# Scan phase: first-column seeding of the recurrence input batched on VectorE and placed by ScalarE, plus a weight-load wait on TensorE

A Trainium2 kernel in raw Bass, reviewed for correctness before it was run.

## The reference

~~~python
import numpy as np
import jax
import jax.numpy as jnp
def _softmax(x, axis=-1):
    return jax.nn.softmax(x, axis=axis)
def _gelu(x):
    return jax.nn.gelu(x, approximate=True)
def _silu(x):
    return jax.nn.silu(x)
def _sigmoid(x):
    return jax.nn.sigmoid(x)
def _layernorm(x, axis=-1, eps=1e-5):
    m = jnp.mean(x, axis=axis, keepdims=True)
    v = jnp.var(x, axis=axis, keepdims=True)
    return (x - m) / jnp.sqrt(v + eps)
def _scatter_add(tgt, idx, src, axis=0):
    return tgt.at[idx].add(src)
def _segment_sum(src, seg, n):
    return jax.ops.segment_sum(src, seg, n)
kernel_name = 'mk_conv_preact_d2_conv_nchw512_1294a0'
def setup_inputs(seed: int = 0):
    np.random.seed(seed)
    _w = jnp.asarray
    def _rec_inputs():
        import jax
        import jax.numpy as jnp
        _gk = jax.random.key(seed)
        x = -0.0002928 + 1 * jax.random.normal(jax.random.fold_in(_gk, 1), (2, 512, 64, 64), jnp.float32)
        return x
    x = _rec_inputs()
    def _L0_conv_setup():
        import jax, jax.numpy as jnp
        import numpy as np
        DIM = 512
        D_STATE = 16
        D_CONV = 4
        D_INNER = 1024
        DT_RANK = 32
        EPS = 1e-05
        def _selective_scan(u, delta, A, Bm, Cm, D_skip):
            def step(h, inp):
                u_t, d_t, b_t, c_t = inp
                dA = jnp.exp(d_t[..., None] * A)
                dBu = (d_t * u_t)[..., None] * b_t[:, None, :]
                h = dA * h + dBu
                y = jnp.einsum('bdn,bn->bd', h, c_t)
                return (h, y)
            B, L, d = u.shape
            h0 = jnp.zeros((B, d, A.shape[1]), u.dtype)
            xs = (u.transpose(1, 0, 2), delta.transpose(1, 0, 2), Bm.transpose(1, 0, 2), Cm.transpose(1, 0, 2))
            _, ys = jax.lax.scan(step, h0, xs)
            y = ys.transpose(1, 0, 2)
            return y + u * D_skip
        def _mamba_layer(x, ln_w, ln_b, in_proj_w, conv_w, conv_b, x_proj_w, dt_proj_w, dt_proj_b, A_log, D_skip, out_proj_w):
            B, C = x.shape[:2]
            img_dims = x.shape[2:]
            xf = x.reshape(B, C, -1).transpose(0, 2, 1)
            mu = jnp.mean(xf, -1, keepdims=True)
            var = jnp.mean(jnp.square(xf - mu), -1, keepdims=True)
            xn = (xf - mu) * jax.lax.rsqrt(var + EPS) * ln_w + ln_b
            xz = xn @ in_proj_w.T
            xin, z = jnp.split(xz, 2, axis=-1)
            xc = xin.transpose(0, 2, 1)
            w = conv_w[:, None, :]
            xc = jax.lax.conv_general_dilated(xc, w, window_strides=(1,), padding=[(D_CONV - 1, 0)], feature_group_count=D_INNER, dimension_numbers=('NCH', 'OIH', 'NCH'))
            xc = jax.nn.silu(xc + conv_b[None, :, None])
            xs = xc.transpose(0, 2, 1)
            x_dbl = xs @ x_proj_w.T
            dt = x_dbl[..., :DT_RANK]
            Bm = x_dbl[..., DT_RANK:DT_RANK + D_STATE]
            Cm = x_dbl[..., DT_RANK + D_STATE:]
            delta = jax.nn.softplus(dt @ dt_proj_w.T + dt_proj_b)
            A = -jnp.exp(A_log)
            y = _selective_scan(xs, delta, A, Bm, Cm, D_skip)
            y = y * jax.nn.silu(z)
            out = y @ out_proj_w.T
            return out.transpose(0, 2, 1).reshape(B, C, *img_dims)
        key = jax.random.key(seed)
        ks = jax.random.split(key, 8)
        s = 0.02
        x = jax.random.normal(ks[0], (2, DIM, 64, 64), jnp.float32)
        in_proj_w = jax.random.normal(ks[1], (2 * D_INNER, DIM), jnp.float32) * s
        conv_w = jax.random.normal(ks[2], (D_INNER, D_CONV), jnp.float32) * 0.25
        conv_b = jnp.zeros((D_INNER,), jnp.float32)
        x_proj_w = jax.random.normal(ks[3], (DT_RANK + 2 * D_STATE, D_INNER), jnp.float32) * s
        dt_proj_w = jax.random.normal(ks[4], (D_INNER, DT_RANK), jnp.float32) * DT_RANK ** (-0.5)
        dt_proj_b = jnp.full((D_INNER,), -4.0, jnp.float32)
        A_log = jnp.log(jnp.broadcast_to(jnp.arange(1, D_STATE + 1, dtype=jnp.float32), (D_INNER, D_STATE)))
        D_skip = jnp.ones((D_INNER,), jnp.float32)
        out_proj_w = jax.random.normal(ks[5], (DIM, D_INNER), jnp.float32) * s
        ln_w = jnp.ones((DIM,), jnp.float32)
        ln_b = jnp.zeros((DIM,), jnp.float32)
        return {'x': x, 'ln_w': ln_w, 'ln_b': ln_b, 'in_proj_w': in_proj_w, 'conv_w': conv_w, 'conv_b': conv_b, 'x_proj_w': x_proj_w, 'dt_proj_w': dt_proj_w, 'dt_proj_b': dt_proj_b, 'A_log': A_log, 'D_skip': D_skip, 'out_proj_w': out_proj_w}
    _L0_conv_all = _L0_conv_setup()
    _L0_conv_in = {k: v for k, v in _L0_conv_all.items() if k in ('ln_w', 'ln_b', 'in_proj_w', 'conv_w', 'conv_b', 'x_proj_w', 'dt_proj_w', 'dt_proj_b', 'A_log', 'D_skip', 'out_proj_w', )}
    del _L0_conv_all
    def _L1_conv_setup():
        import jax, jax.numpy as jnp
        import numpy as np
        MOVING_AVG_RATE = 0.999
        EPS_NORM = 1e-12
        EPS_MEAN = 1e-06
        def _l2norm(a):
            n = jnp.linalg.norm(a, axis=1, keepdims=True)
            return a / jnp.maximum(n, EPS_NORM)
        key = jax.random.key(seed)
        k1, k2 = jax.random.split(key)
        x = jax.random.normal(k1, (8, 512, 64, 64), dtype=jnp.float32)
        m = jax.random.normal(k2, (1024, 512), dtype=jnp.float32)
        return {'x': x, 'm': m}
    _L1_conv_all = _L1_conv_setup()
    _L1_conv_in = {k: v for k, v in _L1_conv_all.items() if k in ('m', )}
    del _L1_conv_all
    return {
        "x": x,
        "L0_conv_ln_w": _L0_conv_in["ln_w"],
        "L0_conv_ln_b": _L0_conv_in["ln_b"],
        "L0_conv_in_proj_w": _L0_conv_in["in_proj_w"],
        "L0_conv_conv_w": _L0_conv_in["conv_w"],
        "L0_conv_conv_b": _L0_conv_in["conv_b"],
        "L0_conv_x_proj_w": _L0_conv_in["x_proj_w"],
        "L0_conv_dt_proj_w": _L0_conv_in["dt_proj_w"],
        "L0_conv_dt_proj_b": _L0_conv_in["dt_proj_b"],
        "L0_conv_A_log": _L0_conv_in["A_log"],
        "L0_conv_D_skip": _L0_conv_in["D_skip"],
        "L0_conv_out_proj_w": _L0_conv_in["out_proj_w"],
        "L1_conv_m": _L1_conv_in["m"],
    }
def reference(x, L0_conv_ln_w, L0_conv_ln_b, L0_conv_in_proj_w, L0_conv_conv_w, L0_conv_conv_b, L0_conv_x_proj_w, L0_conv_dt_proj_w, L0_conv_dt_proj_b, L0_conv_A_log, L0_conv_D_skip, L0_conv_out_proj_w, L1_conv_m):
    import jax
    import jax.numpy as jnp
    def _L0_conv_ref(x, ln_w, ln_b, in_proj_w, conv_w, conv_b, x_proj_w, dt_proj_w, dt_proj_b, A_log, D_skip, out_proj_w):
        import jax, jax.numpy as jnp
        import numpy as np
        DIM = 512
        D_STATE = 16
        D_CONV = 4
        D_INNER = 1024
        DT_RANK = 32
        EPS = 1e-05
        def _selective_scan(u, delta, A, Bm, Cm, D_skip):
            def step(h, inp):
                u_t, d_t, b_t, c_t = inp
                dA = jnp.exp(d_t[..., None] * A)
                dBu = (d_t * u_t)[..., None] * b_t[:, None, :]
                h = dA * h + dBu
                y = jnp.einsum('bdn,bn->bd', h, c_t)
                return (h, y)
            B, L, d = u.shape
            h0 = jnp.zeros((B, d, A.shape[1]), u.dtype)
            xs = (u.transpose(1, 0, 2), delta.transpose(1, 0, 2), Bm.transpose(1, 0, 2), Cm.transpose(1, 0, 2))
            _, ys = jax.lax.scan(step, h0, xs)
            y = ys.transpose(1, 0, 2)
            return y + u * D_skip
        def _mamba_layer(x, ln_w, ln_b, in_proj_w, conv_w, conv_b, x_proj_w, dt_proj_w, dt_proj_b, A_log, D_skip, out_proj_w):
            B, C = x.shape[:2]
            img_dims = x.shape[2:]
            xf = x.reshape(B, C, -1).transpose(0, 2, 1)
            mu = jnp.mean(xf, -1, keepdims=True)
            var = jnp.mean(jnp.square(xf - mu), -1, keepdims=True)
            xn = (xf - mu) * jax.lax.rsqrt(var + EPS) * ln_w + ln_b
            xz = xn @ in_proj_w.T
            xin, z = jnp.split(xz, 2, axis=-1)
            xc = xin.transpose(0, 2, 1)
            w = conv_w[:, None, :]
            xc = jax.lax.conv_general_dilated(xc, w, window_strides=(1,), padding=[(D_CONV - 1, 0)], feature_group_count=D_INNER, dimension_numbers=('NCH', 'OIH', 'NCH'))
            xc = jax.nn.silu(xc + conv_b[None, :, None])
            xs = xc.transpose(0, 2, 1)
            x_dbl = xs @ x_proj_w.T
            dt = x_dbl[..., :DT_RANK]
            Bm = x_dbl[..., DT_RANK:DT_RANK + D_STATE]
            Cm = x_dbl[..., DT_RANK + D_STATE:]
            delta = jax.nn.softplus(dt @ dt_proj_w.T + dt_proj_b)
            A = -jnp.exp(A_log)
            y = _selective_scan(xs, delta, A, Bm, Cm, D_skip)
            y = y * jax.nn.silu(z)
            out = y @ out_proj_w.T
            return out.transpose(0, 2, 1).reshape(B, C, *img_dims)
        return _mamba_layer(x, ln_w, ln_b, in_proj_w, conv_w, conv_b, x_proj_w, dt_proj_w, dt_proj_b, A_log, D_skip, out_proj_w)
    def _L1_conv_ref(x, m):
        import jax, jax.numpy as jnp
        import numpy as np
        MOVING_AVG_RATE = 0.999
        EPS_NORM = 1e-12
        EPS_MEAN = 1e-06
        def _l2norm(a):
            n = jnp.linalg.norm(a, axis=1, keepdims=True)
            return a / jnp.maximum(n, EPS_NORM)
        b, c, h, w = x.shape
        k = m.shape[0]
        xf = jnp.transpose(x, (0, 2, 3, 1)).reshape(-1, c)
        xn = _l2norm(xf)
        mn = _l2norm(m)
        score = xn @ mn.T
        idx = jnp.argmax(score, axis=1)
        counts = jax.ops.segment_sum(jnp.ones(xf.shape[0], dtype=xf.dtype), idx, num_segments=k)
        esum = jax.ops.segment_sum(xf, idx, num_segments=k)
        emean = esum / (counts[:, None] + EPS_MEAN)
        new_m = m * MOVING_AVG_RATE + emean * (1.0 - MOVING_AVG_RATE)
        soft = jax.nn.softmax(score, axis=1)
        out = soft @ new_m
        return jnp.transpose(out.reshape(b, h, w, c), (0, 3, 1, 2))
    def _gn(v, G=32, eps=1e-5):
        B_, C_, H_, W_ = v.shape
        g = v.reshape(B_, G, C_ // G, H_, W_)
        m = jnp.mean(g, axis=(2, 3, 4), keepdims=True)
        s = jnp.var(g, axis=(2, 3, 4), keepdims=True)
        return ((g - m) / jnp.sqrt(s + eps)).reshape(v.shape)
    def _ln_c(v, eps=1e-6):
        m = jnp.mean(v, axis=1, keepdims=True)
        s = jnp.var(v, axis=1, keepdims=True)
        return (v - m) / jnp.sqrt(s + eps)
    def _ln_t(v, eps=1e-5):
        m = jnp.mean(v, axis=-1, keepdims=True)
        s = jnp.var(v, axis=-1, keepdims=True)
        return (v - m) / jnp.sqrt(s + eps)
    def _to_tokens(v):
        B_, C_, H_, W_ = v.shape
        return v.reshape(B_, C_, H_ * W_).transpose(0, 2, 1)
    def _from_tokens(t, like):
        B_, C_, H_, W_ = like.shape
        return t.transpose(0, 2, 1).reshape(B_, C_, H_, W_)
    x = x + _L0_conv_ref(_gn(x), L0_conv_ln_w, L0_conv_ln_b, L0_conv_in_proj_w, L0_conv_conv_w, L0_conv_conv_b, L0_conv_x_proj_w, L0_conv_dt_proj_w, L0_conv_dt_proj_b, L0_conv_A_log, L0_conv_D_skip, L0_conv_out_proj_w)
    x = x + _L1_conv_ref(_gn(x), L1_conv_m)
    return x
_drawn_inputs = setup_inputs
def setup_inputs(seed=0):
    import zlib
    import numpy as np
    out = dict(_drawn_inputs(seed))
    spreads = {'L0_conv_ln_w': (1.0, 0.6),
     'L0_conv_ln_b': (0.0, 0.8),
     'L0_conv_conv_b': (0.0, 0.8),
     'L0_conv_dt_proj_b': (-4.0, 0.6),
     'L0_conv_D_skip': (1.0, 0.6)}
    factors = {'L0_conv_conv_w': 2.739,
     'L0_conv_x_proj_w': 8.0,
     'L0_conv_dt_proj_w': 8.0,
     'L0_conv_A_log': 8.0}
    for name, (base, spread) in spreads.items():
        noise = np.random.default_rng([zlib.crc32(name.encode()), seed]).standard_normal(out[name].shape)
        drawn = base * np.exp(spread * noise) if base else spread * noise
        out[name] = jnp.asarray(drawn.astype(out[name].dtype))
    for name, factor in factors.items():
        out[name] = (out[name] * factor).astype(out[name].dtype)
    return out
~~~

## The kernel before

This version passed the check below.

Parts that the change does not touch are left out, as marked.

~~~python
from contextlib import ExitStack
import concourse.bass as bass
from concourse import mybir
F32 = mybir.dt.float32
F32R = mybir.dt.float32r
U32 = mybir.dt.uint32
ALU = mybir.AluOpType
ACT = mybir.ActivationFunctionType
AXX = mybir.AxisListType.X
P = 128
NB = 2
L = 64 * 64
T = 512
NJ = L // T
NG = NB * NJ
DIM = 512
KC = DIM // P
DI = 1024
KD = DI // P
NS = 16
RANK = 32
TAPS = 4
HIST = TAPS - 1
KM = 1024
KK = KM // P
GN_EPS = 1e-5
LN_EPS = 1e-5
NORM_EPS = 1e-12
MEAN_EPS = 1e-6
RATE = 0.999
DELTA, DU, U, Z = range(4)
class Place:
    def __init__(self, nc, ctx, tag):
        self.nc, self.ctx, self.tag = nc, ctx, tag
    def sb(self, name, shape, dt=F32):
        return self.ctx.enter_context(self.nc.sbuf_tensor(f"{self.tag}_{name}", shape, dt))
    def ps(self, name, shape, dt=F32):
        return self.ctx.enter_context(self.nc.psum_tensor(f"{self.tag}_{name}", shape, dt))
    def sem(self, name):
        return self.ctx.enter_context(self.nc.semaphore(f"{self.tag}_{name}"))
# ... lines 41 to 44 left out
def group_params(nc, tag, keep, stats, scale, shift):
    n = NB * KC
    with ExitStack() as ctx:
# ... lines 48 to 60 left out
        def _(dve):
# ... lines 62 to 68 left out
            dve.wait_ge(step, n + 2)
            nc.vector.tensor_tensor(dev[:], dev[:], dev[:], ALU.mult).then_inc(step, 1)
            dve.wait_ge(step, n + 3)
            nc.vector.tensor_tensor(spread[:], dev[:], mv[:, :, 1], ALU.add).then_inc(step, 1)
            dve.wait_ge(std_done, 1)
            nc.vector.reciprocal(scale[:], std[:]).then_inc(step, 1)
            dve.wait_ge(step, n + 5)
            nc.vector.scalar_tensor_tensor(shift[:], ps[:, 0, 0:n], -1.0, scale[:], ALU.mult, ALU.mult).then_inc(step, 1)
            dve.wait_ge(step, n + 6)
        @block.tensor
# ... lines 79 to 87 left out
def setup(nc, keep, d):
    with ExitStack() as ctx:
# ... lines 90 to 92 left out
        lnb = w.sb("lnb", [P, KC])
        alog = w.sb("alog", [P, KD * NS])
        xt = w.sb("xt", [P, 4, L])
        bias_ps = w.ps("bias_ps", [P, T])
# ... lines 97 to 124 left out
        def _(act):
# ... lines 126 to 129 left out
            for k in range(KC):
                nc.scalar.activation(keep.w_in[0][:, k, :], wf[:, k, :], ACT.Copy, scale=lnw[:, k:k + 1]).then_inc(high, 1)
            act.wait_ge(consts, 16 * n_const)
            nc.scalar.activation(alog[:], alog[:], ACT.Exp).then_inc(exp_done, 1)
# ... lines 134 to 143 left out
        def _(dve):
# ... lines 145 to 148 left out
            for k in range(KC):
                dve.wait_ge(high, k + 1)
                nc.vector.scalar_tensor_tensor(keep.w_in[1][:, k, :], wf[:, k, :], lnw[:, k:k + 1],
                                               keep.w_in[0][:, k, :].bitcast(F32), ALU.mult, ALU.subtract).then_inc(rest, 1)
            with dve.Fori(0, NB * KC // 4) as i:
                for s in range(4):
# ... lines 155 to 160 left out
            dve.wait_ge(exp_done, 1)
            nc.vector.tensor_scalar(keep.neg_a[:], alog[:], -1.0, None, ALU.mult).then_inc(rest, 1)
            dve.wait_ge(rest, KC + 2)
            dve.wait_ge(eps_set, 2)
def front(nc, keep, d):
    with ExitStack() as ctx:
        w = Place(nc, ctx, "fr")
        RING = 6
# ... lines 169 to 229 left out
        NQ = 2 * KD + KD
        def chunks(eng, prologue, main, peeled=1):
            prologue()
            for b in range(NB):
                with eng.Fori(0, NJ - peeled) as j:
                    main(b, j, lambda n: (b, j + n))
                for j in range(NJ - peeled, NJ):
                    main(b, j, lambda n: divmod(b * NJ + j + n, NJ) if b * NJ + j + n < NG else None)
        @block.sync
        def _(sp):
# ... lines 240 to 245 left out
            def main(b, j, after):
# ... lines 247 to 255 left out
                sp.wait_ge(s_du, KD * g + KD + KD)
                sp.dma_start(d.spill[g][:, :, DU, :], du[:]).then_inc(st_du, 16)
                sp.dma_start(d.spill[g][:, :, DELTA, :], delta[:]).then_inc(st_dl, 16)
            for s in (st_u, st_z, st_bc, st_dl, st_du):
# ... lines 260 to 264 left out
        def _(pool):
            def main(b, j, after):
# ... lines 267 to 274 left out
                for m in range(KD):
                    n = KD * g + m
                    pool.wait_ge(s_rc, n + 3)
                    nc.gpsimd.tensor_tensor(delta[:, m, :], delta[:, m, :], du[:, m, :], ALU.add).then_inc(s_dl, 1)
                    pool.wait_ge(s_dl, n + 1 + KD)
                    nc.gpsimd.tensor_tensor(du[:, m, :], u[:, m, :], delta[:, m, :], ALU.mult).then_inc(s_du, 1)
            pool.sem_inc(s_rc, 2)
            pool.sem_inc(s_dl, KD)
# ... lines 283 to 285 left out
        def _(act):
# ... lines 287 to 313 left out
            def main(b, j, after):
# ... lines 315 to 318 left out
                for m in range(KD):
# ... lines 320 to 327 left out
                    nc.scalar.activation(z[:, m, :], mm[:, (q + 1) % RING, :], ACT.Silu,
                                         bias=keep.b_in[:, KD + m:KD + m + 1]).then_inc(s_ev, 1)
                    if m == 2 and after(1):
                        norm_v(after(1)[0], g + 1)
                    if m == 5 and after(1):
                        square(g + 1, g)
                silu_u(g, KD - 1)
                if after(1):
                    root(g + 1)
                act.wait_ge(s_xd, g + 1)
                nc.scalar.activation(dt[0:RANK, :], xd_ps[0:RANK, :], ACT.Copy).then_inc(s_dt, 1)
                act.wait_ge(st_bc, 16 * g + 16)
                nc.scalar.activation(bc[RANK:64, :], xd_ps[RANK:64, :], ACT.Copy).then_inc(s_bc, 1)
                if after(1):
                    act.wait_ge(s_var, g + 3)
# ... lines 343 to 364 left out
        def _(pe):
# ... lines 366 to 382 left out
            def main(b, j, after):
# ... lines 384 to 386 left out
                for q in range(2 * KD):
                    if q == 11 and after(1):
                        mean(g + 1)
                    bank_free(g, q)
# ... lines 391 to 413 left out
        def _(dve):
# ... lines 415 to 421 left out
            def add_blocks(t, n):
                nc.vector.tensor_tensor(half[:], t[:, 0:2, :], t[:, 2:4, :], ALU.add).then_inc(s_half, 1)
                dve.wait_ge(s_half, n + 1)
                nc.vector.tensor_tensor(half[:, 0, :], half[:, 0, :], half[:, 1, :], ALU.add).then_inc(s_pre, 1)
            def add_values(g):
                dve.wait_ge(s_v, g + 1)
# ... lines 428 to 435 left out
            def normalise(g):
                dve.wait_ge(s_sd, g + 1)
                nc.vector.reciprocal(rs[:], sd[:]).then_inc(s_rs, 1)
                dve.wait_ge(s_rs, g + 2)
                nc.vector.tensor_tensor(v[:], v[:], over_blocks(rs), ALU.mult).then_inc(s_xn, 1)
            def split(g):
                dve.wait_ge(s_xn, g + 1)
# ... lines 443 to 453 left out
            def conv(g, m):
# ... lines 455 to 462 left out
                nc.vector.tensor_scalar(acc[:, slot, :], xr[:, slot, 0:T], keep.conv_w[:, m, 0:1],
                                        keep.conv_b[:, m:m + 1], ALU.mult, ALU.add).then_inc(s_cs, 1)
                nc.vector.tensor_copy(hist[:, m, :], xr[:, slot, T:T + HIST]).then_inc(s_cs, 1)
                for i in range(1, TAPS):
                    dve.wait_ge(s_cs, base + 2 + (i if i > 1 else 0))
                    last = nc.vector.scalar_tensor_tensor(acc[:, slot, :], xr[:, slot, i:i + T], keep.conv_w[:, m, i:i + 1],
                                                          acc[:, slot, :], ALU.mult, ALU.add)
                    last.then_inc(s_cs if i < TAPS - 1 else s_cv, 1)
            def rounding_error(g, m):
                n = KD * g + m
                slot = m % 2
                dve.wait_ge(s_e, n + 1)
                dve.wait_ge(s_rc, n + 1)
                nc.vector.tensor_scalar(u1[:, slot, :], e[:, m, :], 1.0, None, ALU.add).then_inc(s_u1, 1)
                dve.wait_ge(s_u1, n + 1)
                nc.vector.scalar_tensor_tensor(u1[:, slot, :], u1[:, slot, :], 1.0, e[:, m, :], ALU.subtract,
                                               ALU.subtract).then_inc(s_c, 1)
            def main(b, j, after):
                g = b * NJ + j
                for m in range(KD):
                    conv(g, m)
                    if m == 3 and after(1):
                        add_values(g + 1)
                    if m == 4 and after(1):
                        centre(g + 1)
                    if m == 6 and after(1):
                        add_squares(g + 1)
                if after(1):
                    normalise(g + 1)
                    split(g + 1)
                for m in range(KD):
                    rounding_error(g, m)
                if after(1) and after(1)[0] != b:
                    dve.wait_ge(s_cs, 5 * KD * (g + 1) + 1)
                    nc.vector.memset(hist[:], 0.0).then_inc(s_zero, 1)
                    dve.wait_ge(s_zero, b + 2)
            chunks(dve, prologue, main)
def scan(nc, keep, d):
    NQ = NS // 4
    NC = KD * NQ
    with ExitStack() as ctx:
        w = Place(nc, ctx, "sc")
        b_all = w.sb("b_all", [P, NS, T])
        c_all = w.sb("c_all", [P, NS, T])
        blk = w.sb("blk", [P, 4, 4, T])
        da = w.sb("da", [P, 2, 4, T])
        dbu = w.sb("dbu", [P, 2, 4, T])
        h = w.sb("h", [P, NQ, 4, T])
        state = w.sb("state", [P, KD, NS])
        e0 = w.sb("e0", [P, 2, NS])
        carry = w.sb("carry", [P, 2, NS])
        yg = w.sb("yg", [P, 2, T])
        w_out = w.sb("w_out", [P, KD, DIM])
        skip = w.sb("skip", [P, KD, P])
        x_res = w.sb("x_res", [P, KC, T])
        y_ps = w.ps("y_ps", [P, 2, T])
        o_ps = w.ps("o_ps", [P, KC, T])
        s_w = w.sem("w_out_loaded")
        s_skip = w.sem("skip_made")
        s_b = [w.sem(f"b_loaded{q}") for q in range(NQ)]
        s_c = [w.sem(f"c_loaded{q}") for q in range(NQ)]
        s_blk = [w.sem(f"block_loaded{i}") for i in range(4)]
        s_x = w.sem("x_loaded")
        s_zero = w.sem("state_zeroed")
        s_gap = w.sem("decay_gap_zeroed")
        s_da = w.sem("da_done")
        s_dbu = w.sem("dbu_done")
        s_h = w.sem("h_done")
        s_st = w.sem("state_kept")
        s_e0 = w.sem("e0_done")
        s_car = w.sem("carry_done")
        s_first = w.sem("first_column_done")
        s_hc = w.sem("hc_done")
        s_acc = w.sem("hc_summed")
        s_y = w.sem("y_done")
        s_yg = w.sem("gated")
        s_op = w.sem("projected")
        s_res = w.sem("x1_done")
        s_sum = w.sem("x1_summed")
        st_x1 = w.sem("x1_stored")
        block = ctx.enter_context(nc.Block())
        x_view = d.x.rearrange("b (k p) (j r) w -> b j p k (r w)", p=P, j=NJ)
        def chunks(eng, body, before=None):
            for b in range(NB):
                if before:
                    before(b)
                body(b, 0, b * NJ, (b - 1, NJ - 1) if b else None)
                with eng.Fori(1, NJ) as j:
                    body(b, j, b * NJ + j, (b, j - 1))
        @block.sync
        def _(sp):
            sp.sem_inc(st_x1, 16)
            def block_in(g, i):
                sp.wait_ge(s_yg, KD * g + i + 1)
                sp.dma_start(blk[:, i % 4], d.spill[g][:, i]).then_inc(s_blk[i % 4], 16)
            def rows_in(g, t, s_t, read, at, q):
                for s in read:
                    sp.wait_ge(s, NC * g + q + 1)
                src = d.bc[g][at + 4 * q:at + 4 * q + 4, :].rearrange("(a n) t -> a n t", a=1)
                sp.dma_start(t[:, 4 * q:4 * q + 4, :], src.broadcast_to([P, 4, T])).then_inc(s_t[q], 16)
            def first_loads(g):
                block_in(g, 0)
                block_in(g, 1)
                for q in range(NQ + 1):
                    if q < NQ:
                        rows_in(g, b_all, s_b, (s_dbu, s_first), 0, q)
                    if q > 0:
                        rows_in(g, c_all, s_c, (s_hc,), NS, q - 1)
                    if q == 1:
                        block_in(g, 2)
            def store(g):
                sp.wait_ge(s_res, KC * g + 2 * KC)
                sp.dma_start(d.x1[g], x_res[:]).then_inc(st_x1, 16)
            def body(b, j, before, more):
                g = b * NJ + j
                for i in range(3, KD):
                    block_in(g, i)
                    if i == 4 and before:
                        store(g - 1)
                    if i == 5:
                        sp.wait_ge(st_x1, 16 * g + 16)
                        sp.dma_start(x_res[:], x_view[b, j]).then_inc(s_x, 16)
                if more:
                    first_loads(g + 1)
            first_loads(0)
            sp.dma_start(w_out[:], d.w_out).then_inc(s_w, 16)
            for b in range(NB):
                body(b, 0, b > 0, True)
                with sp.Fori(1, NJ - 1) as j:
                    body(b, j, True, True)
                body(b, NJ - 1, True, b < NB - 1)
            store(NG - 1)
            sp.wait_ge(st_x1, 16 * NG + 16)
        @block.gpsimd
        def _(pool):
            pool.sem_inc(s_dbu, NQ)
            def body(b, j, g, past):
                for i in range(KD):
                    pool.wait_ge(s_blk[i % 4], 32 * g + 16 * (i // 4) + 16)
                    for q in range(NQ):
                        n = NC * g + NQ * i + q
                        if i == 0:
                            pool.wait_ge(s_b[q], 16 * g + 16)
                        pool.wait_ge(s_h, n + 1)
                        du = blk[:, i % 4, DU:DU + 1, 1:].broadcast_to([P, 4, T - 1])
                        nc.gpsimd.tensor_tensor(dbu[:, q % 2, :, 1:], b_all[:, 4 * q:4 * q + 4, 1:], du,
                                                ALU.mult).then_inc(s_dbu, 1)
            chunks(pool, body)
        @block.scalar
        def _(act):
            def keep_state(k):
                i, q = divmod(k, NQ)
                nc.scalar.activation(state[:, i, 4 * q:4 * q + 4], h[:, k % NQ, :, T - 1], ACT.Copy).then_inc(s_st, 1)
            def first_decay(g, i):
                act.wait_ge(s_blk[i % 4], 32 * g + 16 * (i // 4) + 16)
                act.wait_ge(s_car, KD * g + i + 1)
                nc.scalar.activation(e0[:, i % 2, :], keep.neg_a[:, i * NS:(i + 1) * NS], ACT.Exp,
                                     scale=blk[:, i % 4, DELTA, 0:1]).then_inc(s_e0, 1)
            def x1_out(g, m):
                act.wait_ge(s_op, KC * (KD * g + KD - 1) + m + 1 + 2 * KC)
                nc.scalar.activation(x_res[:, m, :], o_ps[:, m, :], ACT.Copy).then_inc(s_sum, 1)
            def body(b, j, g, past):
                first_decay(g, 0)
                for k in range(NC):
                    i, q = divmod(k, NQ)
                    act.wait_ge(s_h, NC * g + k + 1)
                    if k >= 2:
                        keep_state(k - 2)
                    elif past:
                        keep_state(NC - 2 + k)
                    for r in range(4):
                        c = i * NS + 4 * q + r
                        last = nc.scalar.activation(da[:, k % 2, r, 1:], blk[:, i % 4, DELTA, 1:], ACT.Exp,
                                                    scale=keep.neg_a[:, c:c + 1])
                    last.then_inc(s_da, 1)
                    if 6 <= k < 6 + KC and past:
                        x1_out(g - 1, k - 6)
                    if q == 0 and i < KD - 1:
                        first_decay(g, i + 1)
            act.sem_inc(s_st, NQ)
            act.sem_inc(s_sum, KC)
            chunks(act, body)
            for k in (NC - 2, NC - 1):
                act.wait_ge(s_h, NC * (NG - 1) + k + 3)
                keep_state(k)
            for m in range(KC):
                x1_out(NG - 1, m)
        @block.tensor
        def _(pe):
            pe.sem_inc(s_acc, NQ)
            pe.sem_inc(s_op, 2 * KC)
            pe.wait_ge(s_skip, KD)
            def project(g, i, m):
                pe.wait_ge(s_w, 16)
                if m == 0:
                    pe.wait_ge(s_yg, KD * g + i + 5)
                if i == 0:
                    pe.wait_ge(s_sum, KC * g + m + 1)
                if i == KD - 1:
                    if m == 0:
                        pe.wait_ge(s_x, 16 * g + 16)
                    nc.tensor.matmul(o_ps[:, m, :], keep.ident[:], x_res[:, m, :], start=False, stop=False)
                nc.tensor.matmul(o_ps[:, m, :], w_out[:, i, m * P:(m + 1) * P], yg[:, i % 2, :],
                                 start=(i == 0), stop=(i == KD - 1)).then_inc(s_op, 1)
            def body(b, j, g, past):
                for k in range(NC):
                    i, q = divmod(k, NQ)
                    n = KD * g + i
                    if q == 0:
                        pe.wait_ge(s_blk[i % 4], 32 * g + 16 * (i // 4) + 16)
                        pe.wait_ge(s_yg, n + 3)
                        nc.tensor.matmul(y_ps[:, i % 2, :], skip[:, i, :], blk[:, i % 4, U, :], start=True, stop=False)
                    pe.wait_ge(s_hc, NC * g + k + 1 + NQ)
                    for r in range(4):
                        last = nc.tensor.matmul(y_ps[:, i % 2, :], keep.ident[:], h[:, q, r, :],
                                                start=False, stop=(q == NQ - 1 and r == 3))
                    last.then_inc(s_acc, 1)
                    late, m = divmod(k - 7, KC)
                    if late >= 0:
                        project(g, late, m)
                    elif past:
                        project(g - 1, KD + late, m)
            chunks(pe, body)
            for k in range(NC, NC + 7):
                project(NG - 1, *divmod(k - 7, KC))
        @block.vector
        def _(dve):
            for i in range(KD):
                nc.vector.tensor_scalar(skip[:, i, :], keep.ident[:], keep.dskip[:, i:i + 1], None,
                                        ALU.mult).then_inc(s_skip, 1)
            dve.sem_inc(s_h, 2)
            dve.sem_inc(s_car, 2)
            dve.sem_inc(s_first, NQ)
            nc.vector.memset(da[:, :, :, 0], 0.0).then_inc(s_gap, 1)
            dve.wait_ge(s_gap, 1)
            dve.sem_inc(s_hc, NQ)
            dve.sem_inc(s_yg, 4)
            dve.sem_inc(s_res, KC)
            def before(b):
                dve.wait_ge(s_st, b * NJ * NC + NQ)
                dve.wait_ge(s_car, KD * NJ * b + 2)
                nc.vector.memset(state[:], 0.0).then_inc(s_zero, 1)
                dve.wait_ge(s_zero, b + 1)
            def gate(g, i):
                n = KD * g + i
                dve.wait_ge(s_acc, NC * g + NQ * i + NQ + NQ)
                dve.wait_ge(s_op, KC * n + KC)
                nc.vector.tensor_tensor(yg[:, i % 2, :], y_ps[:, i % 2, :], blk[:, i % 4, Z, :],
                                        ALU.mult).then_inc(s_yg, 1)
            def statistics(g, b, j, m):
                dve.wait_ge(s_sum, KC * g + m + 1 + KC)
                nc.vector.bn_stats(keep.stats[:, b * KC + m, j, :], x_res[:, m, :]).then_inc(s_res, 1)
            def body(b, j, g, past):
                def carry_in(i):
                    dve.wait_ge(s_e0, KD * g + i + 1)
                    nc.vector.tensor_tensor(carry[:, i % 2, :], e0[:, i % 2, :], state[:, i, :], ALU.mult).then_inc(s_car, 1)
                def first_column(k):
                    i, q = divmod(k, NQ)
                    n = NC * g + k
                    dve.wait_ge(s_h, n + 1)
                    dve.wait_ge(s_car, KD * g + i + 3)
                    if i == 0:
                        dve.wait_ge(s_b[q], 16 * g + 16)
                    nc.vector.scalar_tensor_tensor(dbu[:, k % 2, :, 0], b_all[:, 4 * q:4 * q + 4, 0],
                                                   blk[:, i % 4, DU, 0:1], carry[:, i % 2, 4 * q:4 * q + 4],
                                                   ALU.mult, ALU.add).then_inc(s_first, 1)
                def recur(k):
                    n = NC * g + k
                    dve.wait_ge(s_first, n + 1 + NQ)
                    dve.wait_ge(s_da, n + 1)
                    dve.wait_ge(s_dbu, n + 1 + NQ)
                    dve.wait_ge(s_acc, n + 1)
                    flat = [t.rearrange("p r t -> p (r t)") for t in (h[:, k % NQ], da[:, k % 2], dbu[:, k % 2])]
                    nc.vector.tensor_tensor_scan(*flat, 0.0, ALU.mult, ALU.add).then_inc(s_h, 1)
                def weigh(k):
                    i, q = divmod(k, NQ)
                    n = NC * g + k
                    dve.wait_ge(s_h, n + 3)
                    if i == 0:
                        dve.wait_ge(s_c[q], 16 * g + 16)
                    dve.wait_ge(s_st, n + 1 + NQ)
                    nc.vector.tensor_tensor(h[:, k % NQ], h[:, k % NQ], c_all[:, 4 * q:4 * q + 4, :],
                                            ALU.mult).then_inc(s_hc, 1)
                carry_in(0)
                first_column(0)
                for k in range(NC):
                    recur(k)
                    if k % NQ == 2 and k < NC - NQ:
                        carry_in(k // NQ + 1)
                    if k < NC - 1:
                        first_column(k + 1)
                    if k:
                        weigh(k - 1)
                    if k == 2 and past:
                        gate(g - 1, KD - 1)
                    if 9 <= k < 9 + KC and past:
                        statistics(g - 1, *past, k - 9)
                    if k % NQ == 2 and k > NQ:
                        gate(g, k // NQ - 1)
                weigh(NC - 1)
            chunks(dve, body, before)
            gate(NG - 1, KD - 1)
            for m in range(KC):
                statistics(NG - 1, NB - 1, NJ - 1, m)
            dve.wait_ge(s_res, KC * NG + KC)
def memory_setup(nc, keep, d):
    with ExitStack() as ctx:
        w = Place(nc, ctx, "ms")
        mn = w.sb("mn", [P, KK, DIM])
        sq = w.sb("sq", [P, DIM])
        norm = w.sb("norm", [P, KK])
        tr = w.ps("tr", [P, 2, T])
        loads = w.sem("loads")
        s_sq = w.sem("squares")
        s_root = w.sem("root")
        step = w.sem("step")
        s_mn = w.sem("scaled")
        s_tr = w.sem("transposed")
        s_hi = w.sem("high")
        s_lo = w.sem("low")
        block = ctx.enter_context(nc.Block())
        HALVES = [(c, f) for c in range(KC) for f in range(KM // T)]
        PER = T // P
        @block.sync
        def _(sp):
            sp.dma_start(keep.m[:], d.m.rearrange("(k p) c -> p k c", p=P)).then_inc(loads, 16)
            sp.dma_start(keep.iota[:], d.iota.broadcast_to([P, KM])).then_inc(loads, 16)
        @block.scalar
        def _(act):
            act.wait_ge(loads, 32)
            for k in range(KK):
                if k:
                    act.wait_ge(s_sq, k)
                nc.scalar.activation(sq[:], keep.m[:, k, :], ACT.Square, accum_out=norm[:, k:k + 1]).then_inc(s_sq, 1)
            act.wait_ge(s_sq, KK)
            nc.scalar.activation(norm[:], norm[:], ACT.Sqrt).then_inc(s_root, 1)
            for n, (c, f) in enumerate(HALVES):
                act.wait_ge(s_tr, n + 1)
                nc.scalar.activation(keep.mt[0][:, c, f * T:(f + 1) * T], tr[:, n % 2, :], ACT.Copy).then_inc(s_hi, 1)
        @block.tensor
        def _(pe):
# ... lines 804 to 812 left out
        def _(dve):
# ... lines 814 to 818 left out
            for k in range(KK):
                nc.vector.tensor_scalar(mn[:, k, :], keep.m[:, k, :], norm[:, k:k + 1], None, ALU.mult).then_inc(s_mn, 1)
            for n, (c, f) in enumerate(HALVES):
                cols = slice(f * T, (f + 1) * T)
# ... lines 823 to 826 left out
def assign(nc, keep, d):
    SUMS = (0, 2, 4, 6, KK)
    TT = T // P
    with ExitStack() as ctx:
# ... lines 831 to 895 left out
        def _(sp):
# ... lines 897 to 900 left out
            def store(g, u):
                sp.wait_ge(s_et, 2 * TT * g + 4 * TT)
                sp.dma_start(d.soft[g], et[:, u]).then_inc(st_e[u], 16)
            def main(g, u, i, after, first):
                if after(1) is not None:
                    load(g + 1)
                if not first:
                    store(g - 1, 1 - u)
            for u in range(2):
# ... lines 910 to 916 left out
        def _(pool):
            nc.gpsimd.memset(keep.count[:], 0.0).then_inc(s_zc, 1)
            pool.wait_ge(s_zc, 1)
            def main(g, u, i, after, first):
                for s in range(TT):
                    n = TT * g + s
                    pool.wait_ge(s_oh, n + 3)
                    pool.wait_ge(s_ct, n + TT + 1)
                    nc.gpsimd.tensor_tensor(keep.count[:], keep.count[:], oh[:, u, s, :].bitcast(F32),
                                            ALU.add).then_inc(s_ct, 1)
            pool.sem_inc(s_ct, TT + 1)
            chunks(pool, main)
            pool.wait_ge(s_ct, TT * NG + TT + 1)
        @block.scalar
        def _(act):
# ... lines 932 to 938 left out
            def split(g):
                act.wait_ge(s_v, g + 1)
                act.wait_ge(s_sc, TT * g + 1)
                nc.scalar.activation(vp[0][:], v[:], ACT.Copy).then_inc(s_vh, 1)
            def tokens(g, u, s):
                act.wait_ge(s_vt, TT * g + s + 1 + TT)
                if s == 0:
                    act.wait_ge(s_sp, KK * g + KK)
                nc.scalar.activation(xt[0][:, u, s, :], tr_ps[:, s % 2, :], ACT.Copy).then_inc(s_xh, 1)
                act.wait_ge(s_ss, TT * g + s + 1)
                nc.scalar.activation(sq[:], tr_ps[:, s % 2, :], ACT.Square, accum_out=ss[:, s:s + 1]).then_inc(s_ss, 1)
# ... lines 950 to 955 left out
            def turned(g, u, i, s):
                if s == 0:
                    act.wait_ge(st_e[u], 16 * i + 16)
                for f in range(2):
                    act.wait_ge(s_tt, 2 * TT * g + 2 * s + f + 1 + 2 * TT)
                    nc.scalar.activation(et[:, u, 4 * f:4 * f + 4, s * P:(s + 1) * P],
                                         tr_ps[:, f, :].rearrange("p (k t) -> p k t", t=P), ACT.Copy).then_inc(s_et, 1)
            def main(g, u, i, after, first):
                for s in range(TT):
                    tokens(g, u, s)
# ... lines 966 to 968 left out
                for s in range(TT):
                    if s == 0 and not first:
                        turned(g - 1, 1 - u, i, TT - 1)
                    if s == TT - 1 and after(1) is not None:
                        split(g + 1)
                    exp(g, s)
                    if s > 0:
                        turned(g, u, i, s - 1)
                    if s == 1 and after(1) is not None:
                        norm_v(after(1), g + 1)
            act.sem_inc(s_ex, 2)
# ... lines 980 to 986 left out
        def _(pe):
# ... lines 988 to 1007 left out
            def sums(g, u, k):
# ... lines 1009 to 1011 left out
                for s in range(TT):
                    for part in xt:
                        last = nc.tensor.matmul(sum_ps[:, k % 2, :], oh[:, u, s, k * P:(k + 1) * P], part[:, u, s, :],
                                                start=(s == 0 and part is xt[0]), stop=(s == TT - 1 and part is xt[1]))
                last.then_inc(s_sp, 1)
            def main(g, u, i, after, first):
                pe.wait_ge(s_v, g + 1)
                turn_tokens(g, 0)
# ... lines 1020 to 1022 left out
                for s in range(TT):
# ... lines 1024 to 1035 left out
                    for k in range(SUMS[s], SUMS[s + 1]):
                        if not first:
                            sums(g - 1, 1 - u, k)
                    if s > 0:
                        turn_exp(g, s - 1, g if s == 1 else None)
                    elif not first:
                        turn_exp(g - 1, TT - 1, g)
            pe.sem_inc(s_vt, TT)
# ... lines 1044 to 1052 left out
        def _(dve):
# ... lines 1054 to 1067 left out
            def nearest(g, u, s):
# ... lines 1069 to 1075 left out
                if s == 0:
# ... lines 1077 to 1080 left out
                    dve.wait_ge(s_rn, g + 1)
                nc.vector.tensor_scalar(nb[:, s:s + 1], top[:, s, 0:1], rn[:, s:s + 1], -1.0, ALU.mult,
                                        ALU.mult).then_inc(s_nb, 1)
                dve.wait_ge(s_ix, n + 1)
                nc.vector.tensor_copy(idxf[:, s:s + 1], idx[:, s, 0:1]).then_inc(s_if, 1)
# ... lines 1086 to 1090 left out
            def softmax(g, s):
# ... lines 1092 to 1094 left out
                dve.wait_ge(s_er, n + 1)
                nc.vector.tensor_scalar(e[:, s % 2, :], e[:, s % 2, :], er[:, s:s + 1], None, ALU.mult).then_inc(s_en, 1)
            def add(g, k):
                dve.wait_ge(s_sp, KK * g + k + 1 + 2 * KK)
                nc.vector.tensor_tensor(keep.sums[:, k, :], keep.sums[:, k, :], sum_ps[:, k % 2, :], ALU.add).then_inc(s_ad, 1)
            def main(g, u, i, after, first):
                for s in range(TT):
                    tokens(g, u, s)
                for s in range(TT):
                    if s:
                        softmax(g, s - 1)
                    nearest(g, u, s)
                    if s == TT - 1 and after(1) is not None:
                        split(g + 1)
                    for k in range(SUMS[s], SUMS[s + 1]):
                        if not first:
                            add(g - 1, k)
                softmax(g, TT - 1)
            split(0)
            chunks(dve, main)
            for k in range(KK):
                add(NG - 1, k)
            dve.wait_ge(s_ad, KK * NG + 2)
def readout(nc, keep, d):
    with ExitStack() as ctx:
# ... lines 1120 to 1167 left out
        def _(act):
            act.wait_ge(s_nm, KK)
            nc.scalar.activation(nm[0][:], keep.m[:], ACT.Copy).then_inc(s_nh, 1)
            def body(g, u, i):
                act.wait_ge(s_e[u], 16 * i + 16)
                act.wait_ge(s_o, KC * g + KC)
                nc.scalar.activation(ep[0][:, u], et[:, u], ACT.Copy).then_inc(s_eh, 1)
            chunks(act, body)
        @block.tensor
# ... lines 1177 to 1195 left out
        def _(dve):
            dve.sem_inc(s_r, 2 * KC)
            dve.sem_inc(s_el, 2)
            nc.vector.memset(ones[:], 1.0).then_inc(s_one, 1)
            nc.vector.tensor_scalar(keep.m[:], keep.m[:], RATE, None, ALU.mult).then_inc(s_step, 1)
            dve.wait_ge(s_cnt, 1)
            nc.vector.tensor_scalar(share[:], o_ps[:, 0, 0, 0:KK], MEAN_EPS, None, ALU.add).then_inc(s_step, 1)
            dve.wait_ge(s_step, 2)
            nc.vector.reciprocal(share[:], share[:]).then_inc(s_step, 1)
            dve.wait_ge(s_step, 3)
            nc.vector.tensor_scalar(share[:], share[:], 1.0 - RATE, None, ALU.mult).then_inc(s_step, 1)
            dve.wait_ge(s_step, 4)
            for k in range(KK):
                nc.vector.scalar_tensor_tensor(keep.m[:, k, :], keep.sums[:, k, :], share[:, k:k + 1], keep.m[:, k, :],
                                               ALU.mult, ALU.add).then_inc(s_nm, 1)
            dve.wait_ge(s_nh, 1)
            nc.vector.tensor_tensor(nm[1][:], keep.m[:], nm[0][:].bitcast(F32), ALU.subtract).then_inc(s_nl, 1)
# ... lines 1213 to 1215 left out
            def residual(g, u, i):
                dve.wait_ge(s_x[u], 16 * i + 16)
                for m in range(KC):
                    dve.wait_ge(s_o, KC * g + m + 1 + 2 * KC)
                    nc.vector.tensor_tensor(x1[:, u, m, :], x1[:, u, m, :], o_ps[:, u, m, :], ALU.add).then_inc(s_r, 1)
            split(0, 0)
            with dve.Fori(0, NG // 2 - 1) as i:
# ... lines 1223 to 1230 left out
def program(nc, d):
    d.spill = nc.dram_tensor("spill", (NG, P, KD, 4, T), F32).ap()
    d.bc = nc.dram_tensor("bc", (NG, 2 * NS, T), F32).ap()
    d.x1 = nc.dram_tensor("x1", (NG, P, KC, T), F32).ap()
    d.soft = nc.dram_tensor("soft", (NG, P, KK, T), F32).ap()
    keep = Names()
    with ExitStack() as all_phases:
# ... lines 1238 to 1244 left out
        with ExitStack() as mamba:
            w = Place(nc, mamba, "l0")
            keep.neg_a = w.sb("neg_a", [P, KD * NS])
            keep.dskip = w.sb("dskip", [P, KD])
            with ExitStack() as first:
                w = Place(nc, first, "l0f")
                keep.w_in = [w.sb("w_in_hi", [P, KC, 2 * DI], F32R), w.sb("w_in_lo", [P, KC, 2 * DI], F32R)]
                keep.b_in = w.sb("b_in", [P, 2 * KD])
# ... lines 1253 to 1274 left out
def kernel(**inputs):
# ... lines 1276 to 1302 left out
    for name, value in arrays.items():
        value = np.ascontiguousarray(value)
        sent[f"in_{name}"] = value
        d.__dict__[name] = nc.dram_tensor(f"in_{name}", value.shape, mybir.dt.from_np(value.dtype), kind="ExternalInput").ap()
    d.out = nc.dram_tensor("out", (NB, DIM, 64, 64), F32, kind="ExternalOutput").ap()
# ... lines 1308 to 1311 left out
~~~

## The change

The scan seeds each tensor_tensor_scan through column 0 of dbu, which holds decay times carried state plus the first input term. The change computes these seeds for all 16 states of a channel block, block 0 of each chunk excepted, in one small VectorE instruction, into a `first` tile, instead of one instruction per group of four states. ScalarE then copies each group of four into `dbu[:, k % 2, :, 0]` and signals the new `s_fc`, so VectorE issues fewer tiny strided operations. TensorE also drops repeated waits on the `w_out` load.

~~~diff
--- before.py
+++ after.py
@@ -509,9 +509,9 @@
         dbu = w.sb("dbu", [P, 2, 4, T])
         h = w.sb("h", [P, NQ, 4, T])
         state = w.sb("state", [P, KD, NS])
         e0 = w.sb("e0", [P, 2, NS])
-        carry = w.sb("carry", [P, 2, NS])
+        first = w.sb("first", [P, 2, NS])
         yg = w.sb("yg", [P, 2, T])
         w_out = w.sb("w_out", [P, KD, DIM])
         skip = w.sb("skip", [P, KD, P])
         x_res = w.sb("x_res", [P, KC, T])
@@ -531,8 +531,9 @@
         s_st = w.sem("state_kept")
         s_e0 = w.sem("e0_done")
         s_car = w.sem("carry_done")
         s_first = w.sem("first_column_done")
+        s_fc = w.sem("first_column_placed")
         s_hc = w.sem("hc_done")
         s_acc = w.sem("hc_summed")
         s_y = w.sem("y_done")
         s_yg = w.sem("gated")
@@ -636,8 +637,10 @@
                                                     scale=keep.neg_a[:, c:c + 1])
                     last.then_inc(s_da, 1)
                     if 6 <= k < 6 + KC and past:
                         x1_out(g - 1, k - 6)
+                    act.wait_ge(s_first, NC * g + k + 1 + NQ)
+                    nc.scalar.activation(dbu[:, k % 2, :, 0], first[:, i % 2, 4 * q:4 * q + 4], ACT.Copy).then_inc(s_fc, 1)
                     if q == 0 and i < KD - 1:
                         first_decay(g, i + 1)
             act.sem_inc(s_st, NQ)
             act.sem_inc(s_sum, KC)
@@ -652,9 +655,10 @@
             pe.sem_inc(s_acc, NQ)
             pe.sem_inc(s_op, 2 * KC)
             pe.wait_ge(s_skip, KD)
             def project(g, i, m):
-                pe.wait_ge(s_w, 16)
+                if m == 0 and i == 0:
+                    pe.wait_ge(s_w, 16)
                 if m == 0:
                     pe.wait_ge(s_yg, KD * g + i + 5)
                 if i == 0:
                     pe.wait_ge(s_sum, KC * g + m + 1)
@@ -714,22 +718,18 @@
                 nc.vector.bn_stats(keep.stats[:, b * KC + m, j, :], x_res[:, m, :]).then_inc(s_res, 1)
             def body(b, j, g, past):
                 def carry_in(i):
                     dve.wait_ge(s_e0, KD * g + i + 1)
-                    nc.vector.tensor_tensor(carry[:, i % 2, :], e0[:, i % 2, :], state[:, i, :], ALU.mult).then_inc(s_car, 1)
-                def first_column(k):
-                    i, q = divmod(k, NQ)
-                    n = NC * g + k
-                    dve.wait_ge(s_h, n + 1)
+                    nc.vector.tensor_tensor(first[:, i % 2, :], e0[:, i % 2, :], state[:, i, :], ALU.mult).then_inc(s_car, 1)
+                def first_column(i, lo, hi):
                     dve.wait_ge(s_car, KD * g + i + 3)
                     if i == 0:
-                        dve.wait_ge(s_b[q], 16 * g + 16)
-                    nc.vector.scalar_tensor_tensor(dbu[:, k % 2, :, 0], b_all[:, 4 * q:4 * q + 4, 0],
-                                                   blk[:, i % 4, DU, 0:1], carry[:, i % 2, 4 * q:4 * q + 4],
-                                                   ALU.mult, ALU.add).then_inc(s_first, 1)
+                        dve.wait_ge(s_b[lo // 4], 16 * g + 16)
+                    nc.vector.scalar_tensor_tensor(first[:, i % 2, lo:hi], b_all[:, lo:hi, 0], blk[:, i % 4, DU, 0:1],
+                                                   first[:, i % 2, lo:hi], ALU.mult, ALU.add).then_inc(s_first, (hi - lo) // 4)
                 def recur(k):
                     n = NC * g + k
-                    dve.wait_ge(s_first, n + 1 + NQ)
+                    dve.wait_ge(s_fc, n + 1)
                     dve.wait_ge(s_da, n + 1)
                     dve.wait_ge(s_dbu, n + 1 + NQ)
                     dve.wait_ge(s_acc, n + 1)
                     flat = [t.rearrange("p r t -> p (r t)") for t in (h[:, k % NQ], da[:, k % 2], dbu[:, k % 2])]
@@ -743,15 +743,17 @@
                     dve.wait_ge(s_st, n + 1 + NQ)
                     nc.vector.tensor_tensor(h[:, k % NQ], h[:, k % NQ], c_all[:, 4 * q:4 * q + 4, :],
                                             ALU.mult).then_inc(s_hc, 1)
                 carry_in(0)
-                first_column(0)
+                first_column(0, 0, 4)
                 for k in range(NC):
                     recur(k)
+                    if k < NQ - 1:
+                        first_column(0, 4 * k + 4, 4 * k + 8)
                     if k % NQ == 2 and k < NC - NQ:
                         carry_in(k // NQ + 1)
-                    if k < NC - 1:
-                        first_column(k + 1)
+                    if k % NQ == 3 and k < NC - NQ:
+                        first_column(k // NQ + 1, 0, NS)
                     if k:
                         weigh(k - 1)
                     if k == 2 and past:
                         gate(g - 1, KD - 1)
~~~

## The check

The check is the build for the chip, then a run in the instruction-level simulator with its race detector on. The run must end, and the outputs must be finite and agree with the reference within bounds. The ways it can end:

A. it passes
B. a data race: two accesses to the same memory (SBUF, PSUM or DRAM) that nothing orders, a PSUM bank conflict among them
C. a semaphore race: a wait that different increments can meet, or an increment or clear that is not ordered with a wait and can change what the wait sees
D. deadlock or hang: instructions wait on each other for ever, whether the build finds the cycle, the simulator stops, or the run times out
E. NaN or inf turns up in an output or on the way
F. wrong values: finite, but they differ from the reference by more than the check allows
G. a read of memory that was never written or still holds another tile's data, or an access out of bounds
H. the build refuses the kernel: no space, an operand or instruction that the hardware rules do not allow, or a check of the builder such as low-precision accumulation
I. the chip stops the program with an error

## The review, before the run

Constants: NQ = 4, NC = 32, KD = 8. Initial credits are s_first 4, s_st 4, s_h 2 and s_car 2.

**Safe: `first` reuse.** `carry_in(i)` overwrites `first[:, i % 2]` after recur(4(i-1)+2). That recur waited `s_fc, n + 1`, so ScalarE has finished every copy of block i-2. Across chunks, recur(31) covers it. For block 0, the later quarters of `first` are disjoint from the quarter ScalarE is reading.

**Safe: dbu column 0.** ScalarE writes it after `act.wait_ge(s_h, NC * g + k + 1)`, which means recur(k-2) has finished with that slot. Pool writes only columns `1:`. recur(k) waits s_fc = n+1, and the copies number exactly n+1.

**Safe: b_all reload.** SP waits `s_first >= NC*g + q + 1`. After block 6 of the earlier chunk the count is 32g. Block 7's single instruction lifts it to 32g+4 after reading all 16 rows. The s_b waits for all four q occur in block 0, before any `0, NS` read.

**Safe: s_w.** The first projection issued is project(0, 0, 0), because `past` is None in the first body. It still waits, and the PE queue is in order.

**Safe: shapes, blk and numerics.** Both sides of the copy are [P, 4]. The `blk` read is covered through s_e0 and s_car. The arithmetic is unchanged.

**Small doubt: increment of 4.** `.then_inc(s_first, (hi - lo) // 4)` adds 4 from a compute instruction. The counts come out right, and only the builder could object.

**Order inside a chunk.** `weigh(k-1)` on VectorE needs keep_state(k-1), which ScalarE issues at its iteration k+1. ScalarE must first leave iteration k, which now includes `act.wait_ge(s_first, NC * g + k + 1 + NQ)`. Inside a chunk, VectorE issued that first_column before recur(k), so this is met. `x1_out(g-1, k-6)` now also precedes the seed copy. It needs PE step k-3, hence weigh(k-3), which precedes recur(k).

**The chunk boundary does not close.** Take the end of g = 0.

- VectorE ends its body with `weigh(NC - 1)`, where n = 31. It waits `s_st >= n + 1 + NQ` = 36, which needs all 32 keep_state copies of chunk 0.
- keep_state(30) and keep_state(31) are deferred into the next ScalarE body: `elif past: keep_state(NC - 2 + k)` at k = 0 and k = 1.
- In body g = 1 at k = 0, ScalarE passes s_h >= 33, runs keep_state(30), which brings s_st to 35, and writes the da group.
- It then reaches the new wait: `s_first >= 32*1 + 0 + 1 + 4` = 37.
- s_first stands at 4 + 32 = 36. The next increment is `first_column(0, 0, 4)` in VectorE's body for g = 1, which follows `weigh(NC - 1)` of g = 0 in program order.

So VectorE waits for s_st = 36, which only ScalarE's k = 1 can supply. ScalarE waits at k = 0 for s_first = 37, which only VectorE's next body can supply. No other engine increments either semaphore. Pool, PE and SP drain and stop behind them.

In the earlier version ScalarE's k = 0 and k = 1 waited on nothing from VectorE's next body, so keep_state(31) always ran. `before(1)` would form the same cycle at the batch change, since it waits for s_st = 260, but the run does not reach it. A repair would issue both deferred keep_state copies before the first s_first wait of a chunk.

Chunk 0 shows no unordered access before the stall, so the stop should be the first symptom.

Least trusted place: `act.wait_ge(s_first, NC * g + k + 1 + NQ)` at k = 0 of every chunk after the first.

A 3%, B 1%, C 1%, D 92%, E 0%, F 1%, G 0%, H 2%, I 0%.

Forecast: D.

## The result

The version deadlocked.

~~~text
DeadlockException: Deadlock detected!
simulate(): machine quiescent with 28 timeline(s) still parked — deadlock:
  core 0 I-4012: parked on SemWait { wait: SyncWait { sync_type: semaphore, id: 180, ant_name: Some("sc_hc_done"), wait_mode: sem_ge_imm, wait_value: Some(36), wait_reg: None }, receive_overhead_ns: 0 }
  core 0 I-4547: parked on SemWait { wait: SyncWait { sync_type: semaphore, id: 174, ant_name: Some("sc_h_done"), wait_mode: sem_ge_reg, wait_value: None, wait_reg: Some("Pool_tmp_4544") }, receive_overhead_ns: 35 }
  core 0 I-4550: parked on DeviceAcquire { device: Engine { engine: Pool, component: WAIT_STAGE }, role: OTHER, parts: DeviceParts { mask: 65535, mode: 0 } }
  core 0 I-5212: parked on SemWait { wait: SyncWait { sync_type: semaphore, id: 178, ant_name: Some("sc_first_column_done"), wait_mode: sem_ge_reg, wait_value: None, wait_reg: Some("Activation_tmp_5209") }, receive_overhead_ns: 8 }
  core 0 I-5215: parked on DeviceAcquire { device: Engine { engine: Activation, component: WAIT_STAGE }, role: OTHER, parts: DeviceParts { mask: 65535, mode: 0 } }
  core 0 I-6513: parked on DeviceAcquire { device: Engine { engine: PE, component: WAIT_STAGE }, role: OTHER, parts: DeviceParts { mask: 65535, mode: 0 } }
  core 0 I-6513: parked on SemWait { wait: SyncWait { sync_type: semaphore, id: 180, ant_name: Some("sc_hc_done"), wait_mode: sem_ge_imm, wait_value: Some(36), wait_reg: None }, receive_overhead_ns: 29 }
  core 0 I-6514: parked on DeviceAcquire { device: Engine { engine: PE, component: WAIT_STAGE }, role: OTHER, parts: DeviceParts { mask: 65535, mode: 0 } }
  core 0 I-6515: parked on DeviceAcquire { device: Engine { engine: PE, component: WAIT_STAGE }, role: OTHER, parts: DeviceParts { mask: 65535, mode: 0 } }
  core 0 I-6516: parked on DeviceAcquire { device: Engine { engine: PE, component: WAIT_STAGE }, role: OTHER, parts: DeviceParts { mask: 65535, mode: 0 } }
  core 0 I-6518: parked on DeviceAcquire { device: Engine { engine: PE, component: WAIT_STAGE }, role: OTHER, parts: DeviceParts { mask: 65535, mode: 0 } }
  core 0 I-6520: parked on DeviceAcquire { device: Engine { engine: PE, component: WAIT_STAGE }, role: OTHER, parts: DeviceParts { mask: 65535, mode: 0 } }
  core 0 I-7806: parked on SemWait { wait: SyncWait { sync_type: semaphore, id: 175, ant_name: Some("sc_state_kept"), wait_mode: sem_ge_imm, wait_value: Some(36), wait_reg: None }, receive_overhead_ns: 7 }
  core 0 I-7808: parked on DeviceAcquire { device: Engine { engine: DVE, component: WAIT_STAGE }, role: OTHER, parts: DeviceParts { mask: 65535, mode: 0 } }
[cut]
~~~

## The repair

A later version passed the same check. Against the failing version:

~~~diff
--- before.py
+++ after.py
@@ -623,27 +623,30 @@
                 act.wait_ge(s_op, KC * (KD * g + KD - 1) + m + 1 + 2 * KC)
                 nc.scalar.activation(x_res[:, m, :], o_ps[:, m, :], ACT.Copy).then_inc(s_sum, 1)
             def body(b, j, g, past):
                 first_decay(g, 0)
                 for k in range(NC):
                     i, q = divmod(k, NQ)
                     act.wait_ge(s_h, NC * g + k + 1)
                     if k >= 2:
                         keep_state(k - 2)
-                    elif past:
-                        keep_state(NC - 2 + k)
+                    elif k == 0 and past:
+                        keep_state(NC - 2)
                     for r in range(4):
                         c = i * NS + 4 * q + r
                         last = nc.scalar.activation(da[:, k % 2, r, 1:], blk[:, i % 4, DELTA, 1:], ACT.Exp,
                                                     scale=keep.neg_a[:, c:c + 1])
                     last.then_inc(s_da, 1)
                     if 6 <= k < 6 + KC and past:
                         x1_out(g - 1, k - 6)
+                    if k == 0 and past:
+                        act.wait_ge(s_h, NC * g + 2)
+                        keep_state(NC - 1)
                     act.wait_ge(s_first, NC * g + k + 1 + NQ)
                     nc.scalar.activation(dbu[:, k % 2, :, 0], first[:, i % 2, 4 * q:4 * q + 4], ACT.Copy).then_inc(s_fc, 1)
                     if q == 0 and i < KD - 1:
                         first_decay(g, i + 1)
             act.sem_inc(s_st, NQ)
             act.sem_inc(s_sum, KC)
             chunks(act, body)
             for k in (NC - 2, NC - 1):
                 act.wait_ge(s_h, NC * (NG - 1) + k + 3)
~~~

## Which parts matter

Each of these was run through the same check:

- only the part of the repair at lines 632 to 633 (from `elif past:`) of the failing version: deadlocked, as before
- only the part of the repair at lines 641 to 641 (from `act.wait_ge(s_first, NC * g + k + 1 + NQ)`) of the failing version: failed with a data race ("RaceCondition: Single-core race (core 0) / WRITE(sc_h) without proper synchronization with prior op READ(sc_h) which is Activation instruction #1150, but this WRITE is only synchronized with Activation instructions through #1149. / Prior Instruction I-5235 : ACT Activation wait:S[sc_h_done]>=R[Activation_tmp_5232] out=[dt.float32@sc_state_set:[[128, 128], [1, 4]]] in=[dt.float32@sc_h_set+511:[[8192, 128], [512, 4]], 0, 1, 0] func=ActivationFunctionType.Copy  update:S[sc_state_kept]++1")

## Why

**The fault.** The change put `act.wait_ge(s_first, NC * g + k + 1 + NQ)` into every trip of ScalarE's `k` loop. Two state copies of each chunk but the last are deferred into the next ScalarE body by `keep_state(NC - 2 + k)`, at k = 0 and k = 1. The new wait at k = 0 now stands between them.

**Code order on VectorE.** A body ends with `weigh(NC - 1)`, which waits `dve.wait_ge(s_st, n + 1 + NQ)`. The next body opens with `carry_in(0)` and then `first_column(0, 0, 4)`, the next instruction that raises `s_first`.

**Code order on ScalarE.** In the next body, trip k = 0 runs `keep_state(30)`, then the exponentials, then the `s_first` wait. Trip k = 1, with `keep_state(31)`, comes after that wait.

**The numbers at the end of g = 0.** `s_st` starts at 4. Chunk 0 adds 30, and `keep_state(30)` in g = 1 makes it 35. `weigh(31)` wants 31 + 1 + 4 = 36, which only `keep_state(31)` can supply. `s_first` is 4 + 32 = 36, and ScalarE at g = 1, k = 0 wants 32 + 0 + 1 + 4 = 37. Only VectorE's next body can supply that. So VectorE waits for a copy behind ScalarE's wait, and ScalarE waits for a seed behind VectorE's wait.

**The message agrees.**
- I-7806 is parked on `sc_state_kept` with value 36: `weigh(31)` of chunk 0.
- I-5212 is parked on `sc_first_column_done` through a register. Its value is not printed; 37 is counted from the code.
- I-6513 on TensorE wants `sc_hc_done` at 36, which is 31 + 1 + 4 at its last trip of chunk 0. I-4012 wants the same value, which fits the load of `c_all` for g = 1, q = 3 (32 + 3 + 1).
- I-4547 on Pool is parked on `sc_h_done`. With `s_h` at 34, the wait for 35 at the third trip of g = 1 is the first it cannot pass.

The last three are victims, not part of the cycle.

**What the repair does.** It runs `keep_state(NC - 1)` at k = 0, before the `s_first` wait, and guards it with `act.wait_ge(s_h, NC * g + 2)`. The wait at the top of k = 0 proves only `recur(30)`, since `s_h` is then at least 32g + 1. The guard proves `recur(31)`, whose output is copied. Its value was already reached when VectorE stands at `weigh(31)`, so the cycle is gone. This is a cure: each copy still runs once and the counts are unchanged.

**Both parts are needed.**
- Lines 632 to 633 alone delete the k = 1 copy without replacing it. `s_st` stays at 35 and the run deadlocked as before.
- The block at line 641 alone gets past the deadlock but runs `keep_state(31)` twice, at k = 0 and k = 1. The spare increment lifts `s_st` to 37 early in g = 1, exactly what `weigh(0)` of g = 1 wants (32 + 1 + 4). `weigh(0)` may then overwrite `h` before `keep_state(0)` has read it. The race message fits: its read starts at `sc_h_set+511` and writes the start of `sc_state_set`, which is `keep_state` for i = 0, q = 0.

**Not involved.** The rename to `first`, the wide `first_column` and the narrowed `s_w` wait all remain in the passing version.

**Not settled.** The race message does not name the writing instruction or the loop trip. The repair without its `s_h` guard was not run.

## On a chip

It would hang on a chip too, though that was not run: both waits are ordinary semaphore waits in the kernel's code, and each engine's stream stops at its own. The Trainium skill, page "Debugging Trainium Hangs", lists an unsatisfiable set of semaphore waits as a usual cause of a kernel that never returns.

## The review in hindsight

The review was right in letter, place and numbers. The deciding step was to carry the counts across the chunk boundary instead of stopping at the in-chunk order, which it had already found sound. It noticed that "keep_state(30) and keep_state(31) are deferred into the next ScalarE body" and placed the new wait between those two copies. It then set 35 against 36 for `s_st` and 36 against 37 for `s_first`, and checked that no other engine raises either semaphore. The 36 on `sc_state_kept` is in the tool's message.

Its suggested repair, to issue both deferred copies before the first `s_first` wait of a chunk, is what the passing version does. It did not say that the early second copy needs its own `s_h` wait, or that the old k = 1 copy must go. The second omission is the one the partial run punished with a race. It does not weaken the forecast.

## What to carry to other kernels

When a change adds a wait to an engine's loop, look for work of the previous trip that the loop defers past that wait, and ask whether the other engine needs it before it can signal. Work the counts at the boundary between chunks as well as in the middle, because this loop was sound inside a chunk and stuck at its first boundary. When a deferred instruction is moved earlier, remove the old copy and keep the increments at one per item: in the run with the duplicate, the deadlock turned into a data race.
